# A change to a kernel

A Trainium2 kernel in raw Bass. Each change is traced through the code before it is run; then its result is given, and at the end why.

## The inputs

The reference program's inputs, by name, type and shape:

~~~text
dense_ctx: float32 [512, 16]
ids: int32 [512, 32]
tbl_0: float32 [125000, 16]
tbl_1: float32 [12500, 16]
tbl_2: float32 [125000, 16]
tbl_3: float32 [125000, 16]
tbl_4: float32 [125000, 16]
tbl_5: float32 [1250, 16]
tbl_6: float32 [1250, 16]
tbl_7: float32 [1250, 16]
tbl_8: float32 [1000, 16]
tbl_9: float32 [1000, 16]
tbl_10: float32 [1000, 16]
tbl_11: float32 [12500, 16]
tbl_12: float32 [1250, 16]
tbl_13: float32 [125000, 16]
tbl_14: float32 [1250, 16]
tbl_15: float32 [125000, 16]
tbl_16: float32 [1250, 16]
tbl_17: float32 [125000, 16]
tbl_18: float32 [125000, 16]
tbl_19: float32 [1000, 16]
tbl_20: float32 [1000, 16]
tbl_21: float32 [1250, 16]
tbl_22: float32 [12500, 16]
tbl_23: float32 [1000, 16]
tbl_24: float32 [12500, 16]
tbl_25: float32 [12500, 16]
tbl_26: float32 [1250, 16]
tbl_27: float32 [125000, 16]
tbl_28: float32 [12500, 16]
tbl_29: float32 [1000, 16]
tbl_30: float32 [12500, 16]
tbl_31: float32 [1250, 16]
W_top1: float32 [208, 512]
b_top1: float32 [512]
W_top2: float32 [512, 256]
b_top2: float32 [256]
W_top3: float32 [256, 1]
L0_rec_W0: float32 [32, 32, 64]
L0_rec_W1: float32 [32, 64, 64]
L0_rec_W2: float32 [32, 64, 64]
~~~

## The kernel

This version passes the check below. Parts that the changes do not touch are left out, as marked.

~~~python
from contextlib import ExitStack
import numpy as np
import concourse.bass as bass
from concourse import mybir
F32 = mybir.dt.float32
I32 = mybir.dt.int32
ALU = mybir.AluOpType
ACT = mybir.ActivationFunctionType
P = 128
M = 32
D = 16
K = 64
TILE = 512
PAIR = 2 * TILE
UNITS = (32, 32, 64, 64, 64, 64, 64, 64, 64)
SMALL = 2
NC = M * K // P
GC = 2
NG = NC // GC
LC = 4
NL = NC // LC
RING = 5
L2_ORDER = [*range(NG - LC // GC, NG), *range(NG - LC // GC)]
DEFERRED = 5
N0 = 4
G0 = N0 // GC
HALF = M // 2
FG = P // HALF
FC_MAX = PAIR // FG
ROWS = M + HALF
SLOT = ROWS * PAIR
FJ_MAX = M // 2
FJS = tuple(M * n // P for n in UNITS)
H1 = 512
H2 = 256
FIRST_SHIFT = 12
def slot_shift(i):
    return (FIRST_SHIFT + i) % NC
def width(u):
    return D * UNITS[u]
def first_gather(u):
    return sum(FJS[:u])
def mlp_block(u):
    return divmod(sum(UNITS[:u]), P)
def mlp_stage(u):
    return divmod(u - 1, 2) if u else (0, 0)
def build(nc, fold, row_base, dense_t, ids, table, w0_fwd, w0_bwd, w1, w2, w_top1, b_top1, w_top2, b_top2, w_top3, eye, y):
    NU = len(UNITS)
    NB = sum(UNITS) // P
    NJ = sum(FJS)
    ND = dense_t.shape[0]
    C1 = H1 // P
    C2 = H2 // P
    NZ = 3
    x0_dram = nc.dram_tensor("x0_scratch", (NU, ROWS, PAIR), F32, kind="Internal").ap()
    with ExitStack() as ctx:
        def sb(name, shape, dt=F32):
            return ctx.enter_context(nc.sbuf_tensor(name, shape, dt))
        def psum(name, shape):
            return ctx.enter_context(nc.psum_tensor(name, shape, F32))
        def sem(name):
            return ctx.enter_context(nc.semaphore(name))
        ids_sb = sb("ids_sb", [P, NJ], I32)
        base_sb = sb("base_sb", [P, FJS[0] + FJ_MAX], I32)
        rows_sb = sb("rows_sb", [P, NJ], I32)
        gath = [sb(f"gath{q}", [P, FJ_MAX * D]) for q in range(2)]
        ident = sb("ident", [P, P])
        x0_t = sb("x0_t", [P, 2 * P])
        x0rep = sb("x0rep", [P, PAIR])
        x0far = sb("x0far", [P, 2, FC_MAX])
        x0sh_own = [sb(f"x0sh_own{q}", [P, (NC - LC) * PAIR]) for q in range(2)]
        x0sh_shared = sb("x0sh_shared", [P, LC * PAIR])
# ... lines 73 to 83 left out
        z = [[sb(f"z{l}_{n}", [P, P]) for n in range(2)] for l in range(NZ)]
        mlp_in_01 = sb("mlp_in_01", [2 * K, P])
        mlp_in_2d = sb("mlp_in_2d", [K + ND + 1, NB, P])
        h1 = sb("h1", [P, C1, P])
        h2 = sb("h2", [P, C2, P])
        y_sb = sb("y_sb", [1, NB * P])
        w0_bwd_sb = x2_sb[:, 0:(N0 + FG) * K].rearrange("p (c k) -> p c k", k=K)
        acc = [psum(f"acc{n}", [P, TILE]) for n in range(2)]
        x1_ps = psum("x1_ps", [P, PAIR])
        x2_ps = psum("x2_ps", [P, PAIR])
        aux = psum("aux", [P, PAIR])
        y_ps = aux[0:1, TILE:TILE + P]
        ids_in = sem("ids_in")
        base_in = sem("base_in")
        ident_in = sem("ident_in")
        w0_in = sem("w0_in")
        w0b_in = sem("w0b_in")
        w1_in = sem("w1_in")
        w2_in = sem("w2_in")
        mlp_in = sem("mlp_in")
        ones_set = sem("ones_set")
        rows_ready = sem("rows_ready")
# ... lines 106 to 109 left out
        x0_stored = [sem(f"x0_stored{q}") for q in range(2)]
# ... lines 111 to 140 left out
        y_out = sem("y_out")
        def z2_ps(i):
            return aux[0:K, TILE:TILE + P] if i == NB - 1 else aux[0:K, P:2 * P]
        def h1_ps(i):
            return x2_ps[:, 0:TILE] if i == NB - 1 else aux[:, 0:TILE]
        def x0_ps(u):
            return aux[:, TILE + 2 * P:TILE + 2 * P + FJS[u] * D]
        def x0_chunks(u, c, n):
            w = width(u)
            if c < NC - LC:
                return x0sh_own[u % 2][:, c * w:(c + n) * w].rearrange("p (c w) -> p c w", w=w)
            c -= NC - LC
            return x0sh_shared[:, c * w:(c + n) * w].rearrange("p (c w) -> p c w", w=w)
        def ring_slot(u, turn):
            return ring[:, turn % RING, :, 0:width(u)]
        def z_of(u, l):
            i, at = mlp_block(u)
            return z[l][i % 2][:, at:at + UNITS[u]]
        def units_until(i):
            return 2 * i + SMALL + 1
        def gathered_until(u):
            return 16 * sum(FJS[u % 2:u + 1:2])
        def pool_chunks(p):
            if p < SMALL:
                return 8, 9
            return (2, 3, 8, 9, 11) if p >= NU - 2 else (2, 3, 8, 9)
        def dve_chunks(p):
            if p == NU - 1:
                return ((12, 1), (13, 1), (14, 2), (0, 2), (4, 2), (6, 2), (10, 1))
            if p < SMALL:
                return ((14, 2), (0, 2), (2, 2), (4, 2), (6, 2), (10, 2))
            return ((14, 2), (0, 2), (4, 2), (6, 2), (10, 1 if p == NU - 2 else 2))
        def late_dve_chunks(p):
            return dve_chunks(p)[3:] if p == NU - 2 else ()
        def dve_steps(p):
            return len(dve_chunks(p)) + (0 if p == NU - 1 else 2)
        def p2_dve_until(p, c):
            done = sum(dve_steps(n) for n in range(p))
# ... lines 179 to 182 left out
        def p2_pool_until(p, c):
            return sum(len(pool_chunks(n)) for n in range(p)) + pool_chunks(p).index(c) + 1
        PER_PAIR = NG + G0
        def layer1_turn(p, g):
            return G0 + PER_PAIR * p + g
        def layer0_turn(p, n):
            return PER_PAIR * p + n
# ... lines 190 to 199 left out
                return acc[(unit(NU - 2, 1) + (p == NU - 1)) % 2]
            return acc[unit(p, layer) % 2]
        block = ctx.enter_context(nc.Block())
        @block.sync
        def _(sp):
            def wait_stored(p):
                sp.wait_ge(x0_stored[p % 2], 32 * (p // 2 + 1))
            def load_rep(p):
                if p >= 1:
                    sp.wait_ge(rep_copied, p)
                w = width(p)
                src = bass.AP(x0_dram.tensor, p * SLOT, [[w, M], [4 * w, 4], [1, w]])
                sp.dma_start(x0rep[:, 0:w], src).then_inc(rep_in, 16)
            def load_far(p):
                if p >= 1:
                    sp.wait_ge(far_used, p)
                w = width(p)
                src = bass.AP(x0_dram.tensor, p * SLOT, [[w // FG, P], [HALF * w, 2], [1, w // FG]])
                sp.dma_start(x0far[:, :, 0:w // FG], src).then_inc(far_in, 16)
            def load_shifts(p, c, n, then):
                w = width(p)
                src = bass.AP(x0_dram.tensor, p * SLOT + slot_shift(c) * w, [[w, M], [0, 4], [1, n * w]])
                sp.dma_start(x0_chunks(p, c, n), src).then_inc(then, 16)
            def load_own(p, g):
                if p >= 2:
                    sp.wait_ge(p2_used, NL * (p - 2) + (min(2 * g + 3, NL) if width(p) > width(p - 2) else g + 2))
                if g == 0:
                    load_shifts(p, 0, GC, first_in[p % 2])
                    load_shifts(p, GC, LC - GC, own_in[p % 2][0])
                else:
                    load_shifts(p, LC * g, LC, own_in[p % 2][g])
            def load_shared(p):
                if p >= 1:
                    sp.wait_ge(p2_used, NL * (p - 1) + 1)
                load_shifts(p, LC * (NL - 1), LC, shared_in)
            sp.dma_start(ids_sb[:], ids).then_inc(ids_in, 16)
            sp.dma_start(base_sb[:], row_base).then_inc(base_in, 16)
            sp.dma_start(ident[:], eye).then_inc(ident_in, 16)
            sp.dma_start(w0_sb[:], w0_fwd).then_inc(w0_in, 16)
            sp.dma_start(w0_bwd_sb, w0_bwd).then_inc(w0b_in, 16)
            sp.dma_start(w1_sb[:], w1).then_inc(w1_in, 16)
            sp.dma_start(w2_sb[:], w2).then_inc(w2_in, 16)
            sp.dma_start(wt1_sb[:, 0, :], w_top1[0:2 * K, :]).then_inc(mlp_in, 16)
            sp.dma_start(wt1_sb[0:K + ND, 1, :], w_top1[2 * K:NZ * K + ND, :]).then_inc(mlp_in, 16)
            sp.dma_start(fold_sb[:], fold).then_inc(mlp_in, 16)
            sp.dma_start(wt2_sb[:], w_top2.rearrange("(c p) n -> p c n", p=P)).then_inc(mlp_in, 16)
            sp.dma_start(wt3_sb[:], w_top3).then_inc(mlp_in, 16)
            sp.dma_start(wt1_sb[K + ND:K + ND + 1, 1, :], b_top1).then_inc(mlp_in, 16)
            sp.dma_start(bt2_sb[:], b_top2).then_inc(mlp_in, 16)
            sp.wait_ge(ones_set, 1)
            sp.dma_start(mlp_in_2d[K:K + ND, :, :], dense_t.rearrange("n (i b) -> n i b", b=P)).then_inc(mlp_in, 16)
            wait_stored(0)
            load_rep(0)
            load_own(0, 0)
            load_far(0)
            for g in range(1, NL - 1):
                load_own(0, g)
            load_shared(0)
            wait_stored(1)
            load_rep(1)
            load_own(1, 0)
            load_far(1)
            for g in range(1, NL - 1):
                load_own(1, g)
            for p in range(NU - 1):
                load_shared(p + 1)
                if p + 2 < NU:
                    wait_stored(p + 2)
                    load_rep(p + 2)
                    load_own(p + 2, 0)
                    load_far(p + 2)
                    for g in range(1, NL - 1):
                        load_own(p + 2, g)
        @block.gpsimd
        def _(pool):
            ahead = [(p, jj) for p in range(NU) for jj in range(FJS[p])]
            steps = [0]
            def gather(n):
                for p, jj in ahead[:n]:
                    if p >= 2 and jj == 0:
                        pool.wait_ge(transposed, p - 1)
                    pool.indirect_dma_start(
                        out=gath[p % 2][:, D * jj:D * jj + D], out_offset=None, in_=table,
                        in_offset=bass.IndirectOffsetOnAxis(ap=rows_sb[:, first_gather(p) + jj:first_gather(p) + jj + 1],
                                                            axis=0),
                    ).then_inc(gathered[p % 2], 16)
                del ahead[:n]
            def add(out, a, b, then):
                nc.gpsimd.tensor_tensor(out, a, b, ALU.add).then_inc(then, 1)
            def sum_z(p, l):
                r, s = relu_z[l], UNITS[p]
                pool.wait_ge(acc_read, unit(p, l) + 1)
                for n in (4 * s, 2 * s):
                    add(r[:, 0:n], r[:, 0:n], r[:, n:2 * n], z_step)
                    steps[0] += 1
                    pool.wait_ge(z_step, steps[0])
                i, at = mlp_block(p)
                if i >= 2 and at == 0:
                    pool.wait_ge(z_folded, 2 * (i - 1))
                add(z_of(p, l), r[:, 0:s], r[:, s:2 * s], z_added[l])
            def far_products(p):
                pool.wait_ge(far_in, 16 * (p + 1))
                n = width(p) // FG
                nc.gpsimd.tensor_tensor(x0far[:, 0, 0:n], x0far[:, 0, 0:n], x0far[:, 1, 0:n],
                                        ALU.mult).then_inc(far_pool, 1)
            def layer2(p):
                pool.wait_ge(x2_sb_ready, p + 1)
                for c in pool_chunks(p):
                    chunk = x0_chunks(p, c, 1)[:, 0, :]
                    nc.gpsimd.tensor_tensor(chunk, chunk, x2_sb[:, 0:width(p)], ALU.mult).then_inc(p2_pool, 1)
            pool.wait_ge(rows_ready, 1)
            gather(FJS[0])
            pool.wait_ge(rows_ready, 2)
            gather(FJS[1])
            gather(8)
            for p in range(NU):
                before, after = {0: ((2, 2, 2, 2), 0), 1: ((4, 4, 3, 3), 6)}.get(p, ((3, 3, 3, 3), 4))
                pool.wait_ge(ring_ready, layer1_turn(p, 0) + 1)
                if p == 0:
                    sum_z(0, 0)
                gather(before[0])
                pool.wait_ge(ring_ready, layer1_turn(p, 2) + 1)
                if 1 <= p < NU - 1:
# ... lines 323 to 339 left out
        def _(act):
# ... lines 341 to 346 left out
            def spread(p, src, x, step, ready):
                spread_tile(p, src, x, 0, step)
                spread_tile(p, src, x, 1, step).then_inc(ready, 1)
            def keep_z(p, src, l):
                n = width(p) // 2
                nc.scalar.activation(relu_z[l][:, 0:n], src[:, 0:n], ACT.Relu).then_inc(acc_read, 1)
            def layer0_done(p):
                act.wait_ge(ring_used, layer0_turn(p, G0 - 1) + 1)
                act.wait_ge(far_used, p + 1)
                if p:
                    act.wait_ge(ring_ready, layer1_turn(p - 1, NG - 1) + 1)
                if p:
                    spread(p, bank(p, 0), x1_ps, TILE, x1_ready)
                    act.wait_ge(z_added[0], p)
                else:
                    spread_tile(0, bank(0, 0), x1_ps, 0, TILE).then_inc(x1_ready, 1)
                    act.wait_ge(x1_b_ready, 1)
                keep_z(p, bank(p, 0), 0)
            def layer1_done(p):
                act.wait_ge(ring_used, layer1_turn(p, NG - 1) + 1)
                if p:
                    act.wait_ge(p2_dve, sum(dve_steps(n) for n in range(p)) - len(late_dve_chunks(p - 1)))
                for t in range(2):
                    spread_tile(p, bank(p, 1), x2_ps, t, TILE).then_inc(x2_ready, 1)
                if p:
                    act.wait_ge(z_added[1], p)
                keep_z(p, bank(p, 1), 1)
                if p:
                    act.wait_ge(p2_pool, sum(len(pool_chunks(n)) for n in range(p)))
                    act.wait_ge(p2_dve, sum(dve_steps(n) for n in range(p)))
                act.wait_ge(acc_read, unit(p, 1) + 1)
                spread(p, relu_z[1], x2_sb, width(p) // 2, x2_sb_ready)
            def layer2_done(p):
                act.wait_ge(p2_used, NL * (p + 1))
                if p:
                    act.wait_ge(z_added[2], p)
                keep_z(p, bank(p, 2), 2)
            def copy_x0(p):
                act.wait_ge(transposed, p + 1)
                if p:
                    act.wait_ge(x0_stored[(p - 1) % 2], 32 * ((p - 1) // 2 + 1))
                q, base, s, w = p % 2, p * SLOT, UNITS[p], width(p)
                nc.scalar.activation(x0_t[:, 0:4 * s], x0_ps(p), ACT.Copy).then_inc(x0_copied, 1)
                act.wait_ge(x0_copied, p + 1)
                whole = bass.AP(x0_dram.tensor, base, [[s, P], [8 * w, 4], [1, s]])
                act.dma_start(whole, x0_t[:, 0:4 * s].rearrange("p (g b) -> p g b", b=s)).then_inc(x0_stored[q], 16)
                wrap = bass.AP(x0_dram.tensor, base + M * w, [[s, P], [8 * w, 2], [1, s]])
                act.dma_start(wrap, x0_t[:, 0:2 * s].rearrange("p (g b) -> p g b", b=s)).then_inc(x0_stored[q], 16)
            def copy_rep(p):
                act.wait_ge(rep_in, 16 * (p + 1))
                if p:
                    act.wait_ge(ring_ready, layer0_turn(p - 1, G0 - 1) + 1)
                for t in range(width(p) // TILE):
                    last = nc.scalar.activation(aux[:, TILE * t:TILE * t + TILE], x0rep[:, TILE * t:TILE * t + TILE], ACT.Copy)
                last.then_inc(rep_copied, 1)
            def copy_z01(i):
                act.wait_ge(z_folded, 2 * i + 1)
                if i:
                    act.wait_ge(h1_mm, i)
                nc.scalar.activation(mlp_in_01[:], aux[:, 0:P], ACT.Copy).then_inc(mlp_in_ready, 1)
            def copy_z2(i):
                act.wait_ge(z_folded, 2 * i + 2)
                nc.scalar.activation(mlp_in_2d[0:K, i, :], z2_ps(i), ACT.Copy).then_inc(mlp_in_ready, 1)
            def finish_h1(i):
                act.wait_ge(h1_mm, i + 1)
                if i:
                    act.wait_ge(h2_mm, i)
                nc.scalar.activation(h1[:], h1_ps(i).rearrange("p (c n) -> p c n", n=P), ACT.Relu).then_inc(h1_ready, 1)
            def finish_h2(i):
                act.wait_ge(h2_mm, i + 1)
                if i:
                    act.wait_ge(y_mm, i)
                for c in range(C2):
                    last = nc.scalar.activation(h2[:, c, :], aux[:, TILE + P * c:TILE + P * c + P], ACT.Relu,
                                                bias=bt2_sb[:, c:c + 1])
                last.then_inc(h2_ready, 1)
            def finish_y(i):
                act.wait_ge(y_mm, i + 1)
                nc.scalar.activation(y_sb[:, P * i:P * i + P], y_ps, ACT.Copy).then_inc(y_ready, 1)
                act.wait_ge(y_ready, i + 1)
                act.dma_start(bass.AP(y.tensor, P * i, [[P, 1], [1, P]]), y_sb[:, P * i:P * i + P]).then_inc(y_out, 16)
            copy_x0(0)
            copy_rep(0)
            layer0_done(0)
            copy_x0(1)
            act.wait_ge(mlp_in, 8 * 16)
            for p in range(NU):
                i, q = mlp_stage(p)
                if q == 0 and i:
                    copy_z01(i - 1)
                    copy_z2(i - 1)
                    act.wait_ge(mlp_in_ready, 2 * i)
                    if i >= 2:
                        act.wait_ge(y_ready, i - 1)
                if q == 1 and i:
                    act.wait_ge(h1_ready, i)
                if p == NU - 1:
                    finish_h2(i - 1)
                    act.wait_ge(h2_ready, i)
                if p == 2:
                    copy_x0(3)
                if p + 1 < NU:
                    act.wait_ge(x0_copied, p + 2)
                    copy_rep(p + 1)
                layer1_done(p)
                if p + 1 < NU:
                    layer0_done(p + 1)
                if p + 2 < NU and p != 1:
                    copy_x0(p + 2)
                if q == 0 and i:
                    finish_h1(i - 1)
                if p == NU - 2:
                    continue
                if p == NU - 1:
# ... lines 461 to 473 left out
        def _(dve):
            def over(x, p, n):
                return x[:, 0:width(p)].unsqueeze(1).broadcast_to([P, n, width(p)])
            def over_tiles(x, p, n):
                w = width(p) // 2
                tiles = x[:].rearrange("p (t w) -> p t w", w=TILE)[:, :, 0:w]
                return tiles.unsqueeze(1).broadcast_to([P, n, 2, w])
            def by_tile(chunks, p):
                return chunks.rearrange("p c (t w) -> p c t w", t=2)
            def free_turn(turn):
                if turn >= RING:
                    dve.wait_ge(ring_used, turn + 1 - RING)
            def layer0(p):
                q = p % 2
                dve.wait_ge(rep_copied, p + 1)
                for n in range(G0):
                    dve.wait_ge(first_in[q] if n == 0 else own_in[q][0], 16 * (p // 2 + 1))
                    turn = layer0_turn(p, n)
                    free_turn(turn)
                    nc.vector.tensor_tensor(ring_slot(p, turn), x0_chunks(p, GC * n, GC), over(aux, p, GC),
                                            ALU.mult).then_inc(ring_ready, 1)
# ... lines 495 to 520 left out
            def layer2_late(p):
                dve.wait_ge(x2_sb_ready, p + 1)
                for c, n in late_dve_chunks(p):
                    chunk = x0_chunks(p, c, n)
                    nc.vector.tensor_tensor(chunk, chunk, over(x2_sb, p, n), ALU.mult).then_inc(p2_dve, 1)
            def sum_z(p, l, no):
                r, s = relu_z[l], UNITS[p]
                dve.wait_ge(acc_read, unit(p, l) + 1)
                nc.vector.tensor_tensor(r[:, 0:4 * s], r[:, 0:4 * s], r[:, 4 * s:8 * s], ALU.add).then_inc(z_last, 1)
                dve.wait_ge(z_last, 2 * no + 1)
                nc.vector.tensor_tensor(r[:, 0:2 * s], r[:, 0:2 * s], r[:, 2 * s:4 * s], ALU.add).then_inc(z_last, 1)
                dve.wait_ge(z_last, 2 * no + 2)
                nc.vector.tensor_tensor(z_of(p, l), r[:, 0:s], r[:, s:2 * s], ALU.add).then_inc(z_added[l], 1)
            nc.vector.memset(mlp_in_2d[K:K + ND + 1, :, :], 1.0).then_inc(ones_set, 1)
            dve.wait_ge(ids_in, 16)
            dve.wait_ge(base_in, 16)
            small, at = FJS[0], sum(FJS[:SMALL])
            nc.vector.tensor_tensor(rows_sb[:, 0:small], ids_sb[:, 0:small], base_sb[:, 0:small],
                                    ALU.add).then_inc(rows_ready, 1)
            nc.vector.tensor_tensor(rows_sb[:, small:at], ids_sb[:, small:at], base_sb[:, 0:small], ALU.add)
            nc.vector.tensor_tensor(rows_sb[:, at:NJ].rearrange("p (u j) -> p u j", j=FJ_MAX),
                                    ids_sb[:, at:NJ].rearrange("p (u j) -> p u j", j=FJ_MAX),
                                    base_sb[:, small:].unsqueeze(1).broadcast_to([P, NU - SMALL, FJ_MAX]),
                                    ALU.add).then_inc(rows_ready, 1)
            dve.wait_ge(w0_in, 16)
            dve.wait_ge(w0b_in, 16)
            nc.vector.tensor_tensor(w0_sb[:], w0_sb[:], w0_bwd_sb, ALU.add).then_inc(w0_sym, 1)
            layer0(0)
            dve.wait_ge(far_in, 16)
            n = width(0) // FG
            nc.vector.tensor_tensor(x0far[:, 0, 0:n], x0far[:, 0, 0:n], x0far[:, 1, 0:n], ALU.mult).then_inc(far_dve, 1)
            dve.wait_ge(far_used, 1)
            w = width(0) // 2
            for half in range(2):
                last = nc.vector.tensor_scalar(x1_ps[64 * half:64 * half + 64, TILE:TILE + w], bank(0, 0)[64:128, 0:w],
                                               0.0, None, ALU.max)
            last.then_inc(x1_b_ready, 1)
            dve.wait_ge(x1_b_ready, 1)
            for p in range(NU):
                layer1(p)
# ... lines 561 to 568 left out
        def _(pe):
            def both(to, w, prod, n, start, stop):
# ... lines 571 to 573 left out
                return last
            def keep_busy(n, to):
                for _ in range(n):
                    nc.tensor.matmul(to[:, 0:P], ident[:], ident[:], start=True, stop=True)
            def transpose_x0(p):
                pe.wait_ge(gathered[p % 2], gathered_until(p))
                if p:
                    pe.wait_ge(x0_copied, p)
                    if width(p - 1) > TILE:
                        pe.wait_ge(ring_ready, layer0_turn(p - 1, G0 - 1) + 1)
                i = mlp_stage(p)[0] - 2
                if i >= 1:
                    pe.wait_ge(y_ready, i)
                for jh in range(FJS[p] // 8):
                    for t in range(2):
                        last = nc.tensor.matmul(x0_ps(p)[64 * t:64 * t + 64, P * jh:P * jh + P],
                                                gath[p % 2][:, P * jh + 64 * t:P * jh + 64 * t + 64], ident[:],
                                                start=True, stop=True)
                last.then_inc(transposed, 1)
            def begin_unit(p, layer):
                if p == NU - 1 and layer == 2:
                    pe.wait_ge(ring_ready, layer1_turn(p, NG - 1) + 1)
                elif p == NU - 1 and layer == 1:
                    pe.wait_ge(acc_read, unit(p, 0) + 1)
                elif unit(p, layer) >= 2:
                    pe.wait_ge(acc_read, unit(p, 1) + 1 if layer == 2 else unit(p, layer) - 1)
            def layer0(p):
                to, w = bank(p, 0), width(p) // 2
                begin_unit(p, 0)
                for n in range(G0):
                    turn = layer0_turn(p, n)
                    pe.wait_ge(ring_ready, turn + 1)
                    for c in range(GC):
                        done = both(to, w0_sb[:, GC * n + c, :], ring_slot(p, turn)[:, c, :], w, n == 0 and c == 0, False)
                    done.then_inc(ring_used, 1)
                if p == 0:
                    pe.wait_ge(far_dve, 1)
                else:
                    pe.wait_ge(far_pool, p)
                f = width(p) // FG
                for c in range(FG // 2):
                    for t in range(2):
                        done = nc.tensor.matmul(to[64 * t:64 * t + 64, f * c:f * c + f],
                                                w0_sb[:, N0 + FG // 2 * t + c, :], x0far[:, 0, 0:f],
                                                start=False, stop=(c == FG // 2 - 1))
                done.then_inc(far_used, 1)
            def layer1_group(p, g):
                turn = layer1_turn(p, g)
                pe.wait_ge(ring_ready, turn + 1)
                for c in range(GC):
                    done = both(bank(p, 1), w1_sb[:, GC * g + c, :], ring_slot(p, turn)[:, c, :], width(p) // 2,
                                g == 0 and c == 0, g == NG - 1 and c == GC - 1)
                done.then_inc(ring_used, 1)
            def layer2_group(p, n):
                g = L2_ORDER[n]
                for c in range(GC):
                    if GC * g + c in pool_chunks(p):
                        pe.wait_ge(p2_pool, p2_pool_until(p, GC * g + c))
                    else:
                        pe.wait_ge(p2_dve, p2_dve_until(p, GC * g + c))
                    done = both(bank(p, 2), w2_sb[:, GC * g + c, :], x0_chunks(p, GC * g + c, 1)[:, 0, :], width(p) // 2,
                                n == 0 and c == 0, n == NG - 1 and c == GC - 1)
                if (n + 1) * GC % LC == 0:
                    done.then_inc(p2_used, 1)
# ... lines 638 to 644 left out
            def fold_z2(i):
                pe.wait_ge(z_added[2], units_until(i))
                pe.wait_ge(mlp_in_ready, 2 * i + 1)
                nc.tensor.matmul(z2_ps(i), fold_sb[:], z[2][i % 2][:], start=True, stop=True).then_inc(z_folded, 1)
# ... lines 649 to 658 left out
            def mlp_h1_01(i):
                for c in range(C1):
                    nc.tensor.matmul(h1_ps(i)[:, P * c:P * c + P], wt1_sb[:, 0, P * c:P * c + P], mlp_in_01[:],
                                     start=(c == 0), stop=False, skip_group_check=True)
            def mlp_h1_2d(i):
                rows = K + ND + 1
                for c in range(C1):
                    last = nc.tensor.matmul(h1_ps(i)[:, P * c:P * c + P], wt1_sb[0:rows, 1, P * c:P * c + P],
                                            mlp_in_2d[0:rows, i, :], start=False, stop=True, skip_group_check=True)
                last.then_inc(h1_mm, 1)
            def mlp_h1(i):
                pe.wait_ge(mlp_in_ready, 2 * i + 2)
                mlp_h1_01(i)
                mlp_h1_2d(i)
            def mlp_h2(i):
                pe.wait_ge(h1_ready, i + 1)
                for c in range(C1):
                    for n in range(C2):
                        last = nc.tensor.matmul(aux[:, TILE + P * n:TILE + P * n + P], wt2_sb[:, c, P * n:P * n + P],
                                                h1[:, c, :], start=(c == 0 and n == 0), stop=(c == C1 - 1),
                                                skip_group_check=True)
                last.then_inc(h2_mm, 1)
            def mlp_y(i):
                pe.wait_ge(h2_ready, i + 1)
                for c in range(C2):
                    last = nc.tensor.matmul(y_ps, wt3_sb[:, c:c + 1], h2[:, c, :], start=(c == 0), stop=(c == C2 - 1))
                last.then_inc(y_mm, 1)
            pe.wait_ge(ident_in, 16)
            transpose_x0(0)
            keep_busy(32, acc[1])
            pe.wait_ge(w0_sym, 1)
            layer0(0)
            transpose_x0(1)
            pe.wait_ge(w1_in, 16)
            pe.wait_ge(w2_in, 16)
            pe.wait_ge(mlp_in, 8 * 16)
            for p in range(NU):
                i, q = mlp_stage(p)
                begin_unit(p, 1)
                for g in range(NG):
                    if q == 0 and i and g == 2:
                        fold_z01(i - 1)
                    if q == 0 and i and g == 4:
                        fold_z2(i - 1)
                    if p == NU - 1 and g == 2:
                        pe.wait_ge(x0_copied, NU)
                        mlp_h2(i - 1)
                    if p == 2 and g == 1:
                        transpose_x0(3)
                    layer1_group(p, g)
                if p + 1 < NU:
                    layer0(p + 1)
                if p == NU - 1:
                    for n in range(DEFERRED, NG):
                        layer2_group(p - 1, n)
                begin_unit(p, 2)
                for n in range(DEFERRED if p == NU - 2 else NG):
                    if p + 2 < NU and p != 1 and n == (1 if p else 5):
                        transpose_x0(p + 2)
                    if n == 3 and q == 0 and i:
                        pe.wait_ge(ring_ready, layer0_turn(p + 1, G0 - 1) + 1)
                        mlp_h1(i - 1)
                    if n == 3 and q == 1 and i and p + 1 < NU:
                        pe.wait_ge(x0_copied, p + 3)
# ... lines 723 to 737 left out
def layer0_rows():
    part, chunk = np.meshgrid(np.arange(P), np.arange(N0 + FG), indexing="ij")
    near = chunk < N0
    a = np.where(near, part // 4 + 4 * (part % 4), part // FG) % M
    b = np.where(near, part // 4 + FIRST_SHIFT + chunk, part // FG + HALF) % M
    used = near | (part % FG == chunk - N0)
    return M * a + b, M * b + a, used, used & (a != b)
def pair_rows(w):
    part, i = np.meshgrid(np.arange(P), np.arange(NC), indexing="ij")
    return np.ascontiguousarray(w[(part // 4 + slot_shift(i)) % M, part % K])
def gather_places(u):
    n = UNITS[u]
    part, jj = np.meshgrid(np.arange(P), np.arange(FJS[u]), indexing="ij")
    i, at = mlp_block(u)
    sample = P * i + at + part % n
    field = (P // n) * 8 * (jj // 8) + 8 * (part // n) + jj % 8
    return sample, field
def kernel(**inputs):
    import concourse.bacc as bacc
    from concourse.bass_utils import run_bass_kernel_spmd
    fwd, bwd, used_fwd, used_bwd = layer0_rows()
    w0 = np.asarray(inputs["L0_rec_W0"]).reshape(M * M, K)
    ids = np.asarray(inputs["ids"])
    tables = [np.asarray(inputs[f"tbl_{f}"]) for f in range(M)]
    first_row = np.cumsum([0] + [t.shape[0] for t in tables])[:M].astype(np.int32)
    places = [gather_places(u) for u in range(len(UNITS))]
    zero = np.zeros((), np.float32)
    arrays = {
        "dense_t": np.ascontiguousarray(np.asarray(inputs["dense_ctx"]).T),
        "ids": np.ascontiguousarray(np.concatenate([ids[sample, field] for sample, field in places], axis=1)),
        "row_base": np.ascontiguousarray(np.concatenate([first_row[field] for _, field in (places[0], places[SMALL])], axis=1)),
        "table": np.concatenate(tables, axis=0),
        "w0_fwd": np.ascontiguousarray(np.where(used_fwd[:, :, None], w0[fwd], zero)),
        "w0_bwd": np.ascontiguousarray(np.where(used_bwd[:, :, None], w0[bwd], zero)),
        "w1": pair_rows(np.asarray(inputs["L0_rec_W1"])),
        "w2": pair_rows(np.asarray(inputs["L0_rec_W2"])),
        "w_top1": np.ascontiguousarray(inputs["W_top1"]),
        "b_top1": np.ascontiguousarray(np.asarray(inputs["b_top1"]).reshape(1, -1)),
        "w_top2": np.ascontiguousarray(inputs["W_top2"]),
        "b_top2": np.ascontiguousarray(np.asarray(inputs["b_top2"]).reshape(-1, P).T),
        "w_top3": np.ascontiguousarray(np.asarray(inputs["W_top3"]).reshape(-1, P).T),
        "eye": np.eye(P, dtype=np.float32),
        "fold": np.tile(np.eye(K, dtype=np.float32), (2, 1)),
    }
    nc = bacc.Bacc("TRN2", target_bir_lowering=False, num_devices=1)
    ap = {n: nc.dram_tensor(n, a.shape, mybir.dt.from_np(a.dtype), kind="ExternalInput").ap()
          for n, a in arrays.items()}
    y = nc.dram_tensor("y", (ids.shape[0], 1), F32, kind="ExternalOutput").ap()
    build(nc, ap["fold"], ap["row_base"], ap["dense_t"], ap["ids"], ap["table"], ap["w0_fwd"], ap["w0_bwd"],
          ap["w1"], ap["w2"], ap["w_top1"], ap["b_top1"], ap["w_top2"], ap["b_top2"], ap["w_top3"],
          ap["eye"], y)
    r = run_bass_kernel_spmd(nc, [arrays], core_ids=[0])
    return r.results[0]["y"]
~~~

## The check

Each version is built for the chip and then run in the instruction-level simulator with its race detector on. The run must end, and the outputs must be finite and agree with the reference within bounds. A version can fail by a data race, a semaphore race, a deadlock, NaN or inf, wrong values, a read of memory that it has not written, or a refusal by the build. The simulator fills memory that was never written with NaN and refuses most reads of bytes that still belong to an earlier tile. The race detector takes semaphore waits and drains, with what follows from them, as order. Queue order serves between TensorE's matmuls and transposes, except in the row-tile case below; on another engine it does not order a compute instruction's write after an earlier compute instruction's read, whatever the distance. It also counts as data races, when nothing orders them, two engines on one PSUM bank and 32-partition quadrant, reads included; two matmuls from different row tiles of one tiling mode into one bank and quadrant; and two Pool instructions in which different Q7 cores both read or both write the same 16 partitions, the cores being counted from each operand's start partition. A wait on an engine's compute instruction covers its earlier compute instructions. Most reads of SBUF or PSUM bytes last written under another tensor's name are refused, padding included.

## Change 1, to the kernel above

~~~diff
--- before.py
+++ after.py
@@ -29,8 +29,16 @@
 FC_MAX = PAIR // FG
 ROWS = M + HALF
 SLOT = ROWS * PAIR
-FJ_MAX = M // 2
-FJS = tuple(M * n // P for n in UNITS)
+LOOKED = (8, 9, 10, 19, 20, 23)
+FIELDS = tuple(f for f in range(M) if f not in LOOKED) + LOOKED
+LOOK = len(LOOKED)
+LOOK_ROWS = 1000
+RUN = P // D
+LOOK_P = LOOK_ROWS // RUN
+UPPER = (M // 2 - LOOK) // 2
+FJ_MAX = M // 4 + UPPER
+FJS = tuple(M * n // P if n < 64 else FJ_MAX for n in UNITS)
+LATE = sum(UNITS[SMALL:])
 H1 = 512
 H2 = 256
 FIRST_SHIFT = 12
@@ -44,7 +52,7 @@
     return divmod(sum(UNITS[:u]), P)
 def mlp_stage(u):
     return divmod(u - 1, 2) if u else (0, 0)
-def build(nc, fold, row_base, dense_t, ids, table, w0_fwd, w0_bwd, w1, w2, w_top1, b_top1, w_top2, b_top2, w_top3, eye, y):
+def build(nc, fold, row_base, dense_t, ids, ids_late, lo_mask, look, table, w0_fwd, w0_bwd, w1, w2, w_top1, b_top1, w_top2, b_top2, w_top3, eye, y):
     NU = len(UNITS)
     NB = sum(UNITS) // P
     NJ = sum(FJS)
@@ -63,7 +71,7 @@
         ids_sb = sb("ids_sb", [P, NJ], I32)
         base_sb = sb("base_sb", [P, FJS[0] + FJ_MAX], I32)
         rows_sb = sb("rows_sb", [P, NJ], I32)
-        gath = [sb(f"gath{q}", [P, FJ_MAX * D]) for q in range(2)]
+        gath = [sb(f"gath{q}", [P, 2 * P]) for q in range(2)]
         ident = sb("ident", [P, P])
         x0_t = sb("x0_t", [P, 2 * P])
         x0rep = sb("x0rep", [P, PAIR])
@@ -87,15 +95,39 @@
         h1 = sb("h1", [P, C1, P])
         h2 = sb("h2", [P, C2, P])
         y_sb = sb("y_sb", [1, NB * P])
+        looked_sb = sb("looked_sb", [LOOK * D, LATE])
+        spare = [x0sh_own[q][:, (NC - LC) * TILE:] for q in range(2)]
+        late_sb = spare[0][:, 0:LOOK * LATE].bitcast(I32)
+        lo_sb = spare[0][:, LOOK * LATE:2 * LOOK * LATE].bitcast(I32)
+        tab_sb = spare[0][0:LOOK_P, 2 * LOOK * LATE:2 * LOOK * LATE + LOOK * P]
+        hot = [spare[1][0:LOOK_P, LATE * n:LATE * n + LATE] for n in range(3)]
+        picked_sb = [spare[1][:, LATE * (3 + n):LATE * (4 + n)] for n in range(2)]
+        look_sb = spare[1][:, 5 * LATE:5 * LATE + (2 * LOOK - 1) * D + 2]
+        seven_sb = spare[1][:, 5 * LATE + (2 * LOOK - 1) * D + 2:5 * LATE + (2 * LOOK - 1) * D + 3].bitcast(I32)
+        first_row_sb = look_sb[:, (2 * LOOK - 1) * D:(2 * LOOK - 1) * D + 1]
+        place_sb = look_sb[:, (2 * LOOK - 1) * D + 1:(2 * LOOK - 1) * D + 2]
         w0_bwd_sb = x2_sb[:, 0:(N0 + FG) * K].rearrange("p (c k) -> p c k", k=K)
         acc = [psum(f"acc{n}", [P, TILE]) for n in range(2)]
         x1_ps = psum("x1_ps", [P, PAIR])
         x2_ps = psum("x2_ps", [P, PAIR])
         aux = psum("aux", [P, PAIR])
         y_ps = aux[0:1, TILE:TILE + P]
+        run_ps = [x1_ps[:, 0:LATE], x1_ps[:, TILE:TILE + LATE], x2_ps[:, 0:LATE]]
+        looked_ps = x2_ps[0:LOOK * D, TILE:TILE + LATE]
         ids_in = sem("ids_in")
         base_in = sem("base_in")
         ident_in = sem("ident_in")
+        late_in = sem("late_in")
+        look_in = sem("look_in")
+        tab_in = sem("tab_in")
+        lo_ready = sem("lo_ready")
+        hot_ready = sem("hot_ready")
+        run_ready = sem("run_ready")
+        picked_ready = sem("picked_ready")
+        field_done = sem("field_done")
+        looked_copied = sem("looked_copied")
+        looked_stored = sem("looked_stored")
+        gath_cleared = sem("gath_cleared")
         w0_in = sem("w0_in")
         w0b_in = sem("w0b_in")
         w1_in = sem("w1_in")
@@ -144,7 +176,7 @@
         def h1_ps(i):
             return x2_ps[:, 0:TILE] if i == NB - 1 else aux[:, 0:TILE]
         def x0_ps(u):
-            return aux[:, TILE + 2 * P:TILE + 2 * P + FJS[u] * D]
+            return aux[:, TILE + 2 * P:TILE + 2 * P + 4 * UNITS[u]]
         def x0_chunks(u, c, n):
             w = width(u)
             if c < NC - LC:
@@ -160,16 +192,14 @@
             return 2 * i + SMALL + 1
         def gathered_until(u):
             return 16 * sum(FJS[u % 2:u + 1:2])
+        def stored_until(u):
+            return 32 + 48 * (u // 2)
         def pool_chunks(p):
-            if p < SMALL:
-                return 8, 9
-            return (2, 3, 8, 9, 11) if p >= NU - 2 else (2, 3, 8, 9)
+            return (2, 3, 8, 9) if p < SMALL else (2, 3, 8, 9, 11)
         def dve_chunks(p):
             if p == NU - 1:
                 return ((12, 1), (13, 1), (14, 2), (0, 2), (4, 2), (6, 2), (10, 1))
-            if p < SMALL:
-                return ((14, 2), (0, 2), (2, 2), (4, 2), (6, 2), (10, 2))
-            return ((14, 2), (0, 2), (4, 2), (6, 2), (10, 1 if p == NU - 2 else 2))
+            return ((14, 2), (0, 2), (4, 2), (6, 2), (10, 2 if p < SMALL else 1))
         def late_dve_chunks(p):
             return dve_chunks(p)[3:] if p == NU - 2 else ()
         def dve_steps(p):
@@ -203,7 +233,7 @@
         @block.sync
         def _(sp):
             def wait_stored(p):
-                sp.wait_ge(x0_stored[p % 2], 32 * (p // 2 + 1))
+                sp.wait_ge(x0_stored[p % 2], stored_until(p))
             def load_rep(p):
                 if p >= 1:
                     sp.wait_ge(rep_copied, p)
@@ -234,10 +264,24 @@
                 load_shifts(p, LC * (NL - 1), LC, shared_in)
             sp.dma_start(ids_sb[:], ids).then_inc(ids_in, 16)
             sp.dma_start(base_sb[:], row_base).then_inc(base_in, 16)
+            sp.dma_start(look_sb, look).then_inc(look_in, 16)
+            sp.dma_start(seven_sb, lo_mask).then_inc(look_in, 16)
+            for j in range(0, LOOK, 2):
+                src = bass.AP(ids_late.tensor, LATE * j, [[0, P], [1, 2 * LATE]])
+                sp.dma_start(late_sb[:, LATE * j:LATE * j + 2 * LATE], src).then_inc(late_in, 16)
+            src = bass.AP(table.tensor, (table.shape[0] - LOOK * LOOK_ROWS) * D, [[P, LOOK_P], [LOOK_ROWS * D, LOOK], [1, P]])
+            sp.dma_start(tab_sb.rearrange("p (f r) -> p f r", r=P), src).then_inc(tab_in, 16)
             sp.dma_start(ident[:], eye).then_inc(ident_in, 16)
             sp.dma_start(w0_sb[:], w0_fwd).then_inc(w0_in, 16)
             sp.dma_start(w0_bwd_sb, w0_bwd).then_inc(w0b_in, 16)
             sp.dma_start(w1_sb[:], w1).then_inc(w1_in, 16)
+            wait_stored(0)
+            load_rep(0)
+            load_own(0, 0)
+            load_far(0)
+            for g in range(1, NL - 1):
+                load_own(0, g)
+            load_shared(0)
             sp.dma_start(w2_sb[:], w2).then_inc(w2_in, 16)
             sp.dma_start(wt1_sb[:, 0, :], w_top1[0:2 * K, :]).then_inc(mlp_in, 16)
             sp.dma_start(wt1_sb[0:K + ND, 1, :], w_top1[2 * K:NZ * K + ND, :]).then_inc(mlp_in, 16)
@@ -248,13 +292,6 @@
             sp.dma_start(bt2_sb[:], b_top2).then_inc(mlp_in, 16)
             sp.wait_ge(ones_set, 1)
             sp.dma_start(mlp_in_2d[K:K + ND, :, :], dense_t.rearrange("n (i b) -> n i b", b=P)).then_inc(mlp_in, 16)
-            wait_stored(0)
-            load_rep(0)
-            load_own(0, 0)
-            load_far(0)
-            for g in range(1, NL - 1):
-                load_own(0, g)
-            load_shared(0)
             wait_stored(1)
             load_rep(1)
             load_own(1, 0)
@@ -264,6 +301,8 @@
             for p in range(NU - 1):
                 load_shared(p + 1)
                 if p + 2 < NU:
+                    if p == 0:
+                        sp.wait_ge(looked_stored, 16)
                     wait_stored(p + 2)
                     load_rep(p + 2)
                     load_own(p + 2, 0)
@@ -311,9 +350,9 @@
             gather(FJS[0])
             pool.wait_ge(rows_ready, 2)
             gather(FJS[1])
-            gather(8)
+            gather(5)
             for p in range(NU):
-                before, after = {0: ((2, 2, 2, 2), 0), 1: ((4, 4, 3, 3), 6)}.get(p, ((3, 3, 3, 3), 4))
+                before, after = ((3, 2, 2, 1) if p == 0 else (3, 3, 2, 2)), 3
                 pool.wait_ge(ring_ready, layer1_turn(p, 0) + 1)
                 if p == 0:
                     sum_z(0, 0)
@@ -384,14 +423,29 @@
             def copy_x0(p):
                 act.wait_ge(transposed, p + 1)
                 if p:
-                    act.wait_ge(x0_stored[(p - 1) % 2], 32 * ((p - 1) // 2 + 1))
+                    act.wait_ge(x0_stored[(p - 1) % 2], stored_until(p - 1))
                 q, base, s, w = p % 2, p * SLOT, UNITS[p], width(p)
                 nc.scalar.activation(x0_t[:, 0:4 * s], x0_ps(p), ACT.Copy).then_inc(x0_copied, 1)
                 act.wait_ge(x0_copied, p + 1)
-                whole = bass.AP(x0_dram.tensor, base, [[s, P], [8 * w, 4], [1, s]])
-                act.dma_start(whole, x0_t[:, 0:4 * s].rearrange("p (g b) -> p g b", b=s)).then_inc(x0_stored[q], 16)
-                wrap = bass.AP(x0_dram.tensor, base + M * w, [[s, P], [8 * w, 2], [1, s]])
-                act.dma_start(wrap, x0_t[:, 0:2 * s].rearrange("p (g b) -> p g b", b=s)).then_inc(x0_stored[q], 16)
+                if p < SMALL:
+                    whole = bass.AP(x0_dram.tensor, base, [[s, P], [8 * w, 4], [1, s]])
+                    act.dma_start(whole, x0_t[:, 0:4 * s].rearrange("p (g b) -> p g b", b=s)).then_inc(x0_stored[q], 16)
+                    wrap = bass.AP(x0_dram.tensor, base + M * w, [[s, P], [8 * w, 2], [1, s]])
+                    act.dma_start(wrap, x0_t[:, 0:2 * s].rearrange("p (g b) -> p g b", b=s)).then_inc(x0_stored[q], 16)
+                else:
+                    lower = x0_t[:, 0:2 * s].rearrange("p (g b) -> p g b", b=s)
+                    for row in (0, M):
+                        rows = bass.AP(x0_dram.tensor, base + row * w, [[s, P], [8 * w, 2], [1, s]])
+                        act.dma_start(rows, lower).then_inc(x0_stored[q], 16)
+                    upper = bass.AP(x0_dram.tensor, base + HALF * w, [[s, UPPER * D], [UPPER * w, 2], [1, s]])
+                    act.dma_start(upper, x0_t[0:UPPER * D, 2 * s:4 * s].rearrange("p (g b) -> p g b", b=s)).then_inc(x0_stored[q], 16)
+            def store_looked():
+                act.wait_ge(field_done, LOOK)
+                nc.scalar.activation(looked_sb[:], looked_ps, ACT.Copy).then_inc(looked_copied, 1)
+                act.wait_ge(looked_copied, 1)
+                s = UNITS[SMALL]
+                rows = bass.AP(x0_dram.tensor, SMALL * SLOT + (M - LOOK) * width(SMALL), [[s, LOOK * D], [SLOT, NU - SMALL], [1, s]])
+                act.dma_start(rows, looked_sb[:].rearrange("p (u b) -> p u b", b=s)).then_inc(looked_stored, 16)
             def copy_rep(p):
                 act.wait_ge(rep_in, 16 * (p + 1))
                 if p:
@@ -429,9 +483,11 @@
             copy_rep(0)
             layer0_done(0)
             copy_x0(1)
-            act.wait_ge(mlp_in, 8 * 16)
+            store_looked()
             for p in range(NU):
                 i, q = mlp_stage(p)
+                if p == 1:
+                    act.wait_ge(mlp_in, 8 * 16)
                 if q == 0 and i:
                     copy_z01(i - 1)
                     copy_z2(i - 1)
@@ -443,15 +499,13 @@
                 if p == NU - 1:
                     finish_h2(i - 1)
                     act.wait_ge(h2_ready, i)
-                if p == 2:
-                    copy_x0(3)
                 if p + 1 < NU:
                     act.wait_ge(x0_copied, p + 2)
                     copy_rep(p + 1)
                 layer1_done(p)
                 if p + 1 < NU:
                     layer0_done(p + 1)
-                if p + 2 < NU and p != 1:
+                if p + 2 < NU:
                     copy_x0(p + 2)
                 if q == 0 and i:
                     finish_h1(i - 1)
@@ -542,6 +596,30 @@
                                     ids_sb[:, at:NJ].rearrange("p (u j) -> p u j", j=FJ_MAX),
                                     base_sb[:, small:].unsqueeze(1).broadcast_to([P, NU - SMALL, FJ_MAX]),
                                     ALU.add).then_inc(rows_ready, 1)
+            for q in range(2):
+                last = nc.vector.memset(gath[q][:, FJ_MAX * D:], 0.0)
+            last.then_inc(gath_cleared, 1)
+            def take_run(j):
+                dve.wait_ge(late_in, 16 * (j // 2 + 1))
+                ids_j, lo_j = (x[:, LATE * j:LATE * j + LATE] for x in (late_sb, lo_sb))
+                nc.vector.tensor_tensor(lo_j, ids_j, seven_sb.broadcast_to([P, LATE]), ALU.bitwise_and).then_inc(lo_ready, 1)
+                dve.wait_ge(lo_ready, j + 1)
+                if j >= 3:
+                    dve.wait_ge(run_ready, j - 2)
+                nc.vector.scalar_tensor_tensor(hot[j % 3], ids_j[0:LOOK_P], first_row_sb[0:LOOK_P], lo_j[0:LOOK_P],
+                                               ALU.subtract, ALU.is_equal).then_inc(hot_ready, 1)
+            def take_row(j):
+                dve.wait_ge(run_ready, j + 1)
+                if j >= 2:
+                    dve.wait_ge(field_done, j - 1)
+                nc.vector.scalar_tensor_tensor(picked_sb[j % 2], lo_sb[:, LATE * j:LATE * j + LATE], place_sb, run_ps[j % 3],
+                                               ALU.is_equal, ALU.mult).then_inc(picked_ready, 1)
+            dve.wait_ge(look_in, 32)
+            take_run(0)
+            for j in range(1, LOOK):
+                take_run(j)
+                take_row(j - 1)
+            take_row(LOOK - 1)
             dve.wait_ge(w0_in, 16)
             dve.wait_ge(w0b_in, 16)
             nc.vector.tensor_tensor(w0_sb[:], w0_sb[:], w0_bwd_sb, ALU.add).then_inc(w0_sym, 1)
@@ -584,7 +662,7 @@
                 i = mlp_stage(p)[0] - 2
                 if i >= 1:
                     pe.wait_ge(y_ready, i)
-                for jh in range(FJS[p] // 8):
+                for jh in range(UNITS[p] // 32):
                     for t in range(2):
                         last = nc.tensor.matmul(x0_ps(p)[64 * t:64 * t + 64, P * jh:P * jh + P],
                                                 gath[p % 2][:, P * jh + 64 * t:P * jh + 64 * t + 64], ident[:],
@@ -683,17 +761,36 @@
                 for c in range(C2):
                     last = nc.tensor.matmul(y_ps, wt3_sb[:, c:c + 1], h2[:, c, :], start=(c == 0), stop=(c == C2 - 1))
                 last.then_inc(y_mm, 1)
+            def find_run(j):
+                pe.wait_ge(hot_ready, j + 1)
+                if j >= 3:
+                    pe.wait_ge(picked_ready, j - 2)
+                nc.tensor.matmul(run_ps[j % 3], tab_sb[:, P * j:P * j + P], hot[j % 3], start=True, stop=True).then_inc(run_ready, 1)
+            def find_row(j):
+                pe.wait_ge(picked_ready, j + 1)
+                at = D * (LOOK - 1 - j)
+                nc.tensor.matmul(looked_ps, look_sb[:, at:at + LOOK * D], picked_sb[j % 2], start=(j == 0),
+                                 stop=(j == LOOK - 1)).then_inc(field_done, 1)
+            pe.wait_ge(look_in, 32)
+            pe.wait_ge(tab_in, 16)
             pe.wait_ge(ident_in, 16)
-            transpose_x0(0)
-            keep_busy(32, acc[1])
+            pe.wait_ge(gath_cleared, 1)
+            find_run(0)
+            for j in range(1, LOOK):
+                if j == 4:
+                    transpose_x0(0)
+                find_run(j)
+                find_row(j - 1)
+            find_row(LOOK - 1)
+            keep_busy(16, acc[1])
             pe.wait_ge(w0_sym, 1)
             layer0(0)
             transpose_x0(1)
             pe.wait_ge(w1_in, 16)
-            pe.wait_ge(w2_in, 16)
-            pe.wait_ge(mlp_in, 8 * 16)
             for p in range(NU):
                 i, q = mlp_stage(p)
+                if p == 1:
+                    pe.wait_ge(mlp_in, 8 * 16)
                 begin_unit(p, 1)
                 for g in range(NG):
                     if q == 0 and i and g == 2:
@@ -703,17 +800,17 @@
                     if p == NU - 1 and g == 2:
                         pe.wait_ge(x0_copied, NU)
                         mlp_h2(i - 1)
-                    if p == 2 and g == 1:
-                        transpose_x0(3)
                     layer1_group(p, g)
                 if p + 1 < NU:
                     layer0(p + 1)
                 if p == NU - 1:
                     for n in range(DEFERRED, NG):
                         layer2_group(p - 1, n)
+                if p == 0:
+                    pe.wait_ge(w2_in, 16)
                 begin_unit(p, 2)
                 for n in range(DEFERRED if p == NU - 2 else NG):
-                    if p + 2 < NU and p != 1 and n == (1 if p else 5):
+                    if p + 2 < NU and n == (1 if p else 3):
                         transpose_x0(p + 2)
                     if n == 3 and q == 0 and i:
                         pe.wait_ge(ring_ready, layer0_turn(p + 1, G0 - 1) + 1)
@@ -750,27 +847,40 @@
     part, jj = np.meshgrid(np.arange(P), np.arange(FJS[u]), indexing="ij")
     i, at = mlp_block(u)
     sample = P * i + at + part % n
-    field = (P // n) * 8 * (jj // 8) + 8 * (part // n) + jj % 8
-    return sample, field
+    lower = 8 * (part // n) + jj
+    if u < SMALL:
+        return sample, lower
+    return sample, np.where(jj < 8, lower, M // 2 + UPPER * (part // n) + jj - 8)
+def look_arrays():
+    part = np.arange(P)
+    fold = np.zeros((P, (2 * LOOK - 1) * D + 2), np.float32)
+    fold[part, (LOOK - 1) * D + part % D] = 1.0
+    fold[:, -2] = RUN * part
+    fold[:, -1] = part // D
+    return fold
 def kernel(**inputs):
     import concourse.bacc as bacc
     from concourse.bass_utils import run_bass_kernel_spmd
     fwd, bwd, used_fwd, used_bwd = layer0_rows()
-    w0 = np.asarray(inputs["L0_rec_W0"]).reshape(M * M, K)
-    ids = np.asarray(inputs["ids"])
-    tables = [np.asarray(inputs[f"tbl_{f}"]) for f in range(M)]
+    order = np.array(FIELDS)
+    w0 = np.asarray(inputs["L0_rec_W0"])[order][:, order].reshape(M * M, K)
+    ids = np.asarray(inputs["ids"])[:, order]
+    tables = [np.asarray(inputs[f"tbl_{f}"]) for f in FIELDS]
     first_row = np.cumsum([0] + [t.shape[0] for t in tables])[:M].astype(np.int32)
     places = [gather_places(u) for u in range(len(UNITS))]
     zero = np.zeros((), np.float32)
     arrays = {
         "dense_t": np.ascontiguousarray(np.asarray(inputs["dense_ctx"]).T),
         "ids": np.ascontiguousarray(np.concatenate([ids[sample, field] for sample, field in places], axis=1)),
+        "ids_late": np.ascontiguousarray(ids[sum(UNITS[:SMALL]):, M - LOOK:].T),
+        "lo_mask": np.full((P, 1), RUN - 1, np.int32),
+        "look": look_arrays(),
         "row_base": np.ascontiguousarray(np.concatenate([first_row[field] for _, field in (places[0], places[SMALL])], axis=1)),
         "table": np.concatenate(tables, axis=0),
         "w0_fwd": np.ascontiguousarray(np.where(used_fwd[:, :, None], w0[fwd], zero)),
         "w0_bwd": np.ascontiguousarray(np.where(used_bwd[:, :, None], w0[bwd], zero)),
-        "w1": pair_rows(np.asarray(inputs["L0_rec_W1"])),
-        "w2": pair_rows(np.asarray(inputs["L0_rec_W2"])),
+        "w1": pair_rows(np.asarray(inputs["L0_rec_W1"])[order]),
+        "w2": pair_rows(np.asarray(inputs["L0_rec_W2"])[order]),
         "w_top1": np.ascontiguousarray(inputs["W_top1"]),
         "b_top1": np.ascontiguousarray(np.asarray(inputs["b_top1"]).reshape(1, -1)),
         "w_top2": np.ascontiguousarray(inputs["W_top2"]),
@@ -783,8 +893,8 @@
     ap = {n: nc.dram_tensor(n, a.shape, mybir.dt.from_np(a.dtype), kind="ExternalInput").ap()
           for n, a in arrays.items()}
     y = nc.dram_tensor("y", (ids.shape[0], 1), F32, kind="ExternalOutput").ap()
-    build(nc, ap["fold"], ap["row_base"], ap["dense_t"], ap["ids"], ap["table"], ap["w0_fwd"], ap["w0_bwd"],
-          ap["w1"], ap["w2"], ap["w_top1"], ap["b_top1"], ap["w_top2"], ap["b_top2"], ap["w_top3"],
+    build(nc, ap["fold"], ap["row_base"], ap["dense_t"], ap["ids"], ap["ids_late"], ap["lo_mask"], ap["look"],
+          ap["table"], ap["w0_fwd"], ap["w0_bwd"], ap["w1"], ap["w2"], ap["w_top1"], ap["b_top1"], ap["w_top2"], ap["b_top2"], ap["w_top3"],
           ap["eye"], y)
     r = run_bass_kernel_spmd(nc, [arrays], core_ids=[0])
     return r.results[0]["y"]
~~~

### Trace

1. The diff, hunk by hunk.
 - Constants: six looked-up fields (`LOOK = 6`), `LOOK_P = 125`, `UPPER = 5`, `FJ_MAX = 13`, `FJS = (8, 8, 13 x 7)`, `LATE = 448`.
 - Buffers: `gath` is 256 columns and `looked_sb` is new. The spare halves of `x0sh_own[0]` and `x0sh_own[1]` hold late ids, masks, table, hot, picked and fold. `x1_ps` and `x2_ps` banks serve as `run_ps` and `looked_ps`.
 - Eleven semaphores are new. `x0_ps` width, `stored_until`, `pool_chunks` and `dve_chunks` change.
 - SP: new loads, unit 0 loads moved ahead of `w2`, and a wait on `looked_stored`.
 - Pool: gather counts. ACT: three stores per late unit, `store_looked`, `copy_x0(3)` back in the common place, and the `mlp_in` wait moved.
 - DVE: memset of the `gath` tails, `take_run`, `take_row`. PE: `find_run`, `find_row`, and moved waits and transposes.
 - Host: field order, `ids_late`, `lo_mask`, `look_arrays`.

2. Extents. `x0sh_own` has 12 * 1024 = 12288 columns, so each spare starts at 6144. In spare 0, 2 * 2688 + 768 = 6144, an exact fit. In spare 1, 2240 + 178 + 1 = 2419 columns. Units 0 and 1 have width 512 and end at 12 * 512 = 6144, so they are disjoint from the spares. SBUF growth is `looked_sb`, 1792 bytes, less about 180 from the shorter index arrays. The declarations at lines 73 to 83 are left out, so a total cannot be formed.

3. Gather arithmetic. Late unit columns are 13 * 16 = 208. The DVE memset covers 208 to 255, and PE waits `gath_cleared` before any transpose. Pool issues 8 + 8 + 5, then 8 at p=0, which completes unit 2 (13). Then 3 + 10 = 13 completes unit 3 at p=1, and the pattern repeats. The total is 107. `base_sb` is 8 + 13 = 21 columns, matching `places[0]` and `places[SMALL]`; the remaining 91 = 7 * 13 reshapes cleanly.

4. Do the DRAM rows get filled? A late unit writes rows 0 to 15, the wrap 32 to 47, and upper rows 16 + 5g for g = 0, 1, which is 16 to 25. `store_looked` writes rows 26 to 31 of all seven late units. That is three DMAs per late unit, so `stored_until(2)` = 32 + 48 = 80. SP additionally waits `looked_stored` 16 before unit 2. All rows are covered.

5. Lookup values. Partition k of `tab_sb` holds rows 8k to 8k+7. `hot` is ids - 8k == lo, with lo = ids & 7, a one-hot row. `run_ps` partition 16r + d is row 8k + r, and `place_sb` is part // 16. `find_row` at j takes columns from 16(5-j), so the one at column 80 + d lands on output 16j + d. For j=0 that is outputs 0 to 15, for j=5 outputs 80 to 95. The values agree, assuming 1000-row tables in those fields. `take_row` has just one PSUM input, and both DVE inputs start at partition 0.

6. Reuse of `hot`, `picked` and the PSUM banks. `take_run(3)` waits `run_ready` 1, so `find_run(0)` has read `hot[0]`. `find_run(3)` waits `picked_ready` 1, so `take_row(0)` has left bank `run_ps[0]`. `take_row(2)` waits `field_done` 1. The last trips, j=5, wait 3, 3 and 4. `looked_ps` has its own bank, and its single `start` at j=0 clears nothing else. ACT reads it after `field_done` 6 and waits `looked_copied` before later writing `x2_ps`. For `x1_ps`, ACT's `ring_used` wait follows PE's `w0_sym` wait, which covers the DVE reads. These close.

7. Who orders the new DMA loads before their reads? `look_in` has two DMAs and is waited at 32, the total. `tab_in` is one DMA waited at 16. For `late_in` the lines are:
 `for j in range(0, LOOK, 2): ... sp.dma_start(late_sb[:, LATE * j:LATE * j + 2 * LATE], src).then_inc(late_in, 16)`.
 Three DMAs are issued back to back with no SP wait between them. The DVE reader is `dve.wait_ge(late_in, 16 * (j // 2 + 1))`: 16 for j = 0, 1; 32 for j = 2, 3; 48 for j = 4, 5.

8. Can a wait of 16 be met by something other than the first load? DVE's path to `take_run(0)` waits `ids_in`, `base_in` and `look_in`, each fed by other DMAs. None holds back the second and third `late_in` loads, already queued. The Trainium skill's DMA page states that completion is not FIFO per issuing engine, and that two DMAs in flight on one semaphore let a wait for one pass on the other's engine completions. With the value at 16, the increments may come from `late_sb` columns 896 to 1791 or 1792 to 2687. `take_run(0)` then reads columns 0 to 447 with no proven order. The 32 wait has the same defect; only 48 is the full count.

9. Is this form used soundly elsewhere in the kernel? `mlp_in` is waited solely at its total of 8 * 16. `load_own` gives its two g=0 loads separate semaphores, `first_in` and `own_in[q][0]`. `x0_stored` is split by parity, with ACT waiting each store group before the next. `gathered` alternates by parity, and unit 2 waits `transposed`. In each, no partial count is taken over DMAs in flight together. `late_in` is therefore a new kind of wait, and no printed line orders its three increments.

10. Remaining places. The `w2_in` wait precedes layer 2 of p=0. The `mlp_in` waits at p=1 precede the first MLP stage at p=3. `transpose_x0(3)` at p=1, n=1 needs `ring_ready` from `layer0(2)`, whose inputs depend on layer 2 of p=0, already issued; no cycle shows. In the startup chain, `take_run(j)` precedes `take_row(j-1)` while PE runs `find_run(j)` before `find_row(j-1)`, so it advances. `transpose_x0(0)` at j=4 depends only on gathers, clears and the `ident` load. Refilling `x0sh_own[0]` for unit 2 follows `looked_stored`, which chains through `field_done` 6 back to all lookup reads. Hidden parts (`layer1`, `layer2`, `p2_dve_until`) are not judged.

11. Weighing. The arithmetic, bank reuse and deadlock questions close. The open fault is `late_in`: partial waits of 16 and 32 over three concurrent DMAs that share one semaphore. It is reached at `take_run(0)`, before any later stage. The unordered read of `late_sb` is its consequence, while the wait itself is what different increments can meet. The forecast is a semaphore race.

Verdict before the run: it fails with a semaphore race (chance of passing: 10 in 100).

### Result

The version failed with a semaphore race.

~~~text
SemaphoreRace: DVE (I-1203) waits for semaphore $103 late_in >= 16, which can be met by SP (I-56) (incremented it to 16) and also by SP (I-58) (incremented it to 48): on hardware the wait may pass after either.
~~~

## Trying a fix

Steps 7 and 8 found this fault. SP (I-56), which took `late_in` to 16, and SP (I-58), which took it to 48, are loads in flight together, so DVE (I-1203) can pass its wait of 16 on either. Each load needs its own semaphore, waited at its full 16; the other new counters show no partial count over concurrent loads.

~~~diff
--- before.py
+++ after.py
@@ -118,5 +118,5 @@
         base_in = sem("base_in")
         ident_in = sem("ident_in")
-        late_in = sem("late_in")
+        late_in = [sem(f"late_in{n}") for n in range(LOOK // 2)]
         look_in = sem("look_in")
         tab_in = sem("tab_in")
@@ -269,5 +269,5 @@
             for j in range(0, LOOK, 2):
                 src = bass.AP(ids_late.tensor, LATE * j, [[0, P], [1, 2 * LATE]])
-                sp.dma_start(late_sb[:, LATE * j:LATE * j + 2 * LATE], src).then_inc(late_in, 16)
+                sp.dma_start(late_sb[:, LATE * j:LATE * j + 2 * LATE], src).then_inc(late_in[j // 2], 16)
             src = bass.AP(table.tensor, (table.shape[0] - LOOK * LOOK_ROWS) * D, [[P, LOOK_P], [LOOK_ROWS * D, LOOK], [1, P]])
             sp.dma_start(tab_sb.rearrange("p (f r) -> p f r", r=P), src).then_inc(tab_in, 16)
@@ -601,5 +601,5 @@
             last.then_inc(gath_cleared, 1)
             def take_run(j):
-                dve.wait_ge(late_in, 16 * (j // 2 + 1))
+                dve.wait_ge(late_in[j // 2], 16)
                 ids_j, lo_j = (x[:, LATE * j:LATE * j + LATE] for x in (late_sb, lo_sb))
                 nc.vector.tensor_tensor(lo_j, ids_j, seven_sb.broadcast_to([P, LATE]), ALU.bitwise_and).then_inc(lo_ready, 1)
~~~

Each pair of `take_run` calls now waits for the full 16 of the one load that fills its two columns blocks of `late_sb`, and no other DMA raises that semaphore. Two semaphores are added, and no buffer grows. What remains is a second fault behind the first: the moved transposes, the new chunk split against the left-out `layer1` and `layer2`, or the values of the lookup. The printed orders for these close, so a pass is likely. Chance of passing: 79 in 100.

The patched version passed the check.

The run confirms that the waits on `late_in` were the fault that the check reported; the patched version was not run on a chip. The patch cures it: each `take_run` waits for the full 16 of its own load, and the later loads may still be in flight during the first lookups. It gives up two semaphores. "Each load needs its own semaphore" is too strong, since waiting for 48 in every `take_run` would also order the reads, at the cost of that overlap.

## Why change 1 failed

The deciding rule is in the Trainium skill's DMA page: each SDMA engine that takes part in a DMA posts its own +1, so DMAs in flight on one semaphore can fill each other's count. Before the change DVE read ids only behind `ids_in`, which one DMA raises to its full 16. On a chip, `take_run(0)` could pass early and read `late_sb` columns before they land, giving wrong one-hot rows. That harm is possible under the rule, but was not run.

The trace in hindsight. Steps 7 and 8 decided it and hold. Step 9 correctly set this form apart from `mlp_in`. Step 5 assumed 1000-row tables, step 2 could form no SBUF total, and step 10 left `layer1`, `layer2` and `p2_dve_until` unjudged. The patched version keeps all those lines and changes only `late_in`, so its pass answers space, and answers lookup values, bank reuse and deadlock for the simulator alone. The trace named no second fault, and none showed.

To carry over. When a change issues several DMAs back to back on one semaphore, check what each wait leaves uncounted. A wait for fewer than all of them is safe only where every increment that it does not count is ordered after the wait, or after the increments that it counts. Where neither order holds, wait for the total, or give the loads that are waited for apart from the others a semaphore of their own.
